# A change to a kernel

A Trainium2 kernel in raw Bass. Each change is traced through the code before it is run; then its result is given, and at the end why.

## The inputs

The reference program's inputs, by name, type and shape:

~~~text
x: float32 [16, 128, 128]
ctx_1024: float32 [16, 128, 128]
fside_BxS2_0: float32 [16, 128]
itok_BxS2_0_7: int32 [16, 128]
mask_BxS2_bf0: bool [16, 128]
L0_attn_w_qkv: float32 [128, 384]
L0_attn_w_out: float32 [128, 128]
L0_xattn_Wq: float32 [128, 128]
L0_xattn_Wk_b: float32 [8, 128, 128]
L0_xattn_Wv_b: float32 [8, 128, 128]
L0_xattn_Wo: float32 [128, 128]
L0_xattn_bo: float32 [128]
L0_ffn_in_proj_w: float32 [384, 128]
L0_ffn_in_proj_b: float32 [384]
L0_ffn_out_proj_w: float32 [128, 128]
L0_ffn_out_proj_b: float32 [128]
L0_ffn_ln1_g: float32 [128]
L0_ffn_ln1_b: float32 [128]
L0_ffn_ln2_g: float32 [128]
L0_ffn_ln2_b: float32 [128]
L0_ffn_wg: float32 [128, 8]
L0_ffn_w1: float32 [8, 128, 512]
L0_ffn_b1: float32 [8, 512]
L0_ffn_w2: float32 [8, 512, 128]
L0_ffn_b2: float32 [8, 128]
~~~

## The kernel

This version passes the check below. Parts that the changes do not touch are left out, as marked.

~~~python
import numpy as np
import concourse.bass as bass
from concourse import mybir
from contextlib import ExitStack
B, S, D = 16, 128, 128
H, HD = 16, 8
NBUCKET = 8
MH, MHD = 4, 32
E, FF = 8, 512
CAP = B * S // E
EPS = 1e-5
MASKED = float(2 ** 100)
QUADS = 4
T = 2 * B
PERIODS = range(-4, T + 6)
Y0_STATS, Y0_ROWS, Y0_TURN = 20, 21, 22
def live(t):
    return 0 <= t < T
SORT_TILES = 23
SORT_GROUP = 4
SORT_GROUPS = 6
SORT_FROM = 6
def sort_group(p):
    return p - SORT_FROM if 0 <= p - SORT_FROM < SORT_GROUPS else None
def tiles_of(i):
    return range(SORT_GROUP * i, min(SORT_GROUP * (i + 1), SORT_TILES))
def decoder_kernel(nc, x, ctx, fside, fsideT, itokT, pad, padT, w_qkv, w_out, wq, wkv, wo, bo,
# ... lines 28 to 31 left out
    ALU, ACT, AX = mybir.AluOpType, mybir.ActivationFunctionType, mybir.AxisListType
    FC = FF // 128
    nloads = [0]
    NPOS = S // B
    st = ExitStack()
    with st:
        def sb(name, shape, dt=f32):
            return st.enter_context(nc.sbuf_tensor(name, shape, dt))
        def sem(name):
            return st.enter_context(nc.semaphore(name))
        w_qkv_sb = sb("w_qkv_sb", [128, 3 * D])
        w_out_sb = sb("w_out_sb", [128, 2, D])
# ... lines 44 to 56 left out
        ident = sb("ident", [128, 128])
# ... lines 58 to 60 left out
        before = sb("before", [128, 128], bf16)
# ... lines 62 to 64 left out
        heads = sb("heads", [128, 2, QUADS])
# ... lines 66 to 89 left out
        xn = sb("xn", [128, D])
        xnT = sb("xnT", [128, S])
        kv_sb = sb("kv_sb", [128, B, 2 * D])
        mexp = sb("mexp", [128, E, D])
        qk_sb = sb("qk_sb", [128, 4, 2, S])
# ... lines 95 to 103 left out
        ofT = sb("ofT", [128, S])
        loop_room = p_sb[:, :, :, :, :].rearrange("p u j r k -> p (u j r k)")
        kTm, qTm = (loop_room[:, 1024 * i:1024 * (i + 1)].rearrange("p (u j k) -> p u j k", u=2, j=QUADS)
                    for i in range(2))
# ... lines 108 to 122 left out
        earlier = room[:, 6132:6196].rearrange("p (e f) -> p e f", e=NBUCKET)
# ... lines 124 to 145 left out
        def over_wkv(n, *dims):
            used[0] += n
            part = spare[:, used[0] - n:used[0]]
            return part.rearrange("p (a b) -> p a b", b=dims[0]) if dims else part
# ... lines 150 to 159 left out
        pick_bf = sb("pick_bf", [128, B, E], bf16)
        def kblk(rows, g, n):
            half = (kv_sb[rows, :, :].rearrange("p b n -> p (b n)"),
                    w1t_sb[rows, :, :, :].rearrange("p a b c -> p (a b c)"))[g // 8]\
                .rearrange("p (g j s) -> p g j s", g=B // 2, j=MH)
            return half[:, g % 8:g % 8 + n]
        ps = st.enter_context(nc.psum_tensor("ps", [128, 8, 512], f32))
        bank = [ps[:, i, :] for i in range(8)]
# ... lines 168 to 188 left out
        sT_done = [s["sT_0"], s["sT_1"], s["sT_2"], s["sT_3"]]
        block = st.enter_context(nc.Block())
        def bcast(v):
            return v.unsqueeze(2).broadcast_to([128, B, E])
        def group(g):
            return slice(32 * g, 32 * g + 32)
        def v_slots(t):
            pairs = vaug[:, t % 4, :, :].rearrange("p h c -> p (h c)").rearrange("p (m c) -> p m c", c=64)
            return bass.AP(pairs.tensor, pairs.offset, [list(pairs.ap[0]), [64, H // 2], [48, 2], [1, HD]])
        def keysT(t):
            return qk_sb[:, t % 4, 1, :]
        @block.sync
        def _(sp):
# ... lines 202 to 204 left out
            sp.dma_start(x_sb[:, 4:B, :], x[4:B].rearrange("b s d -> s b d")).then_inc(s["x_rest_in"], 16)
            sp.dma_start(w_out_sb[:, 0, :], w_out).then_inc(s["attn_w_in"], 16)
            sp.dma_start(ctx_sb[:, :, :], ctx.rearrange("b s d -> s b d")).then_inc(s["ctx_in"], 16)
            sp.wait_ge(s["zeros_ready"], 1)
# ... lines 209 to 214 left out
            sp.dma_start(wq_sb[:, :], wq).then_inc(s["xw_in"], 16)
            sp.dma_start(w_out_sb[:, 1, :], wo).then_inc(s["xw_in"], 16)
            sp.dma_start(bo_rows[:, :], bo.partition_broadcast(128)).then_inc(s["xw_in"], 16)
            loads = [(w1t_sb[:, :, :, :], w1t.rearrange("e (c p) d -> p e c d", p=128)),
# ... lines 219 to 230 left out
            def bucket_weights(i):
                for t in tiles_of(i):
                    e = sp.value_load(tile_bucket[0:1, t:t + 1], min_val=0, max_val=NBUCKET - 1)
                    sp.dma_start(wkv_sb[:, t % 8, :], wkv[bass.ds(e, 1), :, :].rearrange("o d n -> d (o n)"))\
                      .then_inc(wkv_in[i % 2], 16)
            def masks_to_rows(i):
                sp.wait_ge(s["xmask_ready"], 4 * i + 4)
                sp.wait_ge(s["xmaskT_ready"], 4 * i + 4)
                for a in range(2):
                    sp.dma_start(mask_rows[a, :, 4 * i:4 * i + 4, :], both_masks[:, a, 4 * i:4 * i + 4, :])\
                      .then_inc(s["masks_out"], 16)
            def masks_by_group(i):
                sp.wait_ge(s["masks_out"], 32 * i + 32)
                if i == 3:
                    for g in range(QUADS):
                        sp.wait_ge(sT_done[g], B + 4)
                for a in range(2):
                    rows = mask_rows[a, :, 4 * i:4 * i + 4, :].rearrange("(c r) b k -> r c (b k)", r=32)
                    for g in range(QUADS):
                        sp.dma_start(masks[i][group(g), a].rearrange("r c b k -> r c (b k)"), rows)\
                          .then_inc(masks_in[i], 16)
# ... lines 252 to 255 left out
            rows = ctx_sorted.rearrange("(t p) d -> p t d", p=128)
            sp.dma_start(srt[:, 0:SORT_GROUP, :], rows[:, 0:SORT_GROUP]).then_inc(s["sorted_in"], 16)
            sp.dma_start(srt[:, SORT_GROUP:SORT_TILES, :], rows[:, SORT_GROUP:]).then_inc(s["sorted_rest_in"], 16)
            for i in range(SORT_GROUPS):
                n = len(tiles_of(i))
                sp.wait_ge(s["kvs_copied"], 2 * i + 2)
                rows = kv_sorted[512 * i:512 * i + 128 * n].rearrange("(t p) n -> p t n", p=128)
                sp.dma_start(rows, kv_stage[:, i % 2, 0:n, :]).then_inc(kvs_stored[i % 2], 16)
                if i + 2 < SORT_GROUPS:
                    bucket_weights(i + 2)
# ... lines 266 to 283 left out
        def _(dve):
# ... lines 285 to 294 left out
            def negative_pick():
                dve.wait_ge(s["consts_in"], 48)
                dve.tensor_copy(negsel[:, :, :], heads[:, 1, :].unsqueeze(2).broadcast_to([128, QUADS, S]))\
                   .then_inc(s["ones_ready"], 1)
            def scale_wq():
                dve.wait_ge(s["wqkv_in"], 16)
                dve.tensor_scalar(w_qkv_sb[:, 0:D], w_qkv_sb[:, 0:D], HD ** -0.5, None, ALU.mult)\
                   .then_inc(s["wq_ready"], 1)
            def norm_stats(t):
                if t == 0:
                    dve.wait_ge(s["x_in"], 16)
                if t == 1:
                    dve.wait_ge(s["x_more_in"], 16)
                if t == 4:
                    dve.wait_ge(s["x_rest_in"], 16)
                if t >= B:
                    dve.wait_ge(s["resid_done"], t - B + 1)
                dve.bn_stats(stats[:, :], x_sb[:, t % B, :]).then_inc(s["bn_step"], 1)
            def norm_aggregate(t):
                dve.wait_ge(s["bn_step"], 2 * t + 1)
                if t >= 1:
                    dve.wait_ge(s["xn_ready"], t)
                dve.bn_aggr(mv[:, :], stats[:, :]).then_inc(s["bn_step"], 1)
            def norm_variance(t):
                dve.wait_ge(s["bn_step"], 2 * t + 2)
                if t >= 1:
                    dve.wait_ge(s["pow_done"], t)
                dve.tensor_scalar(veps[:, :], mv[:, 1:2], EPS, None, ALU.add).then_inc(s["veps_ready"], 1)
            def norm_rows(t):
                dve.wait_ge(s["pow_done"], t + 1)
                if t >= 1:
                    dve.wait_ge(s["xT_done"], t)
                dve.tensor_scalar(xn[:, :], x_sb[:, t % B, :], mv[:, 0:1], rstd[:, :],
                                  ALU.subtract, ALU.mult).then_inc(s["xn_ready"], 1)
            def spread(dst, rows):
                return dve.tensor_tensor(dst, rows.unsqueeze(1).broadcast_to([128, QUADS, S]),
                                         heads[:, 0, :].unsqueeze(2).broadcast_to([128, QUADS, S]), ALU.mult)
            def keys_by_head(t):
                if t == 0:
                    dve.wait_ge(s["consts_in"], 48)
                dve.wait_ge(s["qk_copied"], t + 1)
                if t >= 2:
                    dve.wait_ge(s["s_low"], 2 * t - 2)
                    dve.wait_ge(s["s_high"], 2 * t - 2)
                spread(kTm[:, t % 2, :, :], keysT(t)).then_inc(s["kTm_ready"], 1)
            def queries_by_head(t):
                dve.wait_ge(s["qk_copied"], t + 1)
                if t >= 2:
                    for g in range(QUADS):
                        dve.wait_ge(sT_done[g], t - 1)
                spread(qTm[:, t % 2, :, :], qk_sb[:, t % 4, 0, :]).then_inc(s["qTm_ready"], 1)
            def maxima(t):
                m4 = m_pad[:, :].rearrange("p (g c) -> p g c", c=32)
                if t >= 1:
                    dve.wait_ge(s["mT_done"], t)
                dve.wait_ge(s["s_low"], 2 * t + 2)
                dve.tensor_reduce(m4[:, 0:2, 0:QUADS], ps[:, 0:2, :].rearrange("p g (j k) -> p g j k", j=QUADS),
                                  AX.X, ALU.max).then_inc(s["max_low"], 1)
                dve.wait_ge(s["s_high"], 2 * t + 2)
                dve.tensor_reduce(m4[:, 2:4, 0:QUADS], ps[:, 2:4, :].rearrange("p g (j k) -> p g j k", j=QUADS),
                                  AX.X, ALU.max).then_inc(s["max_high"], 1)
            def divide(t):
                dve.wait_ge(s["oTT_done"], t + 1)
                o16 = bank[3][:, 0:2 * S].rearrange("p (h c) -> p h c", c=16)
                dve.reciprocal(rden[:, :], o16[:, :, HD]).then_inc(s["den_done"], 1)
                dve.wait_ge(s["den_done"], t + 1)
                if t >= 2:
                    dve.wait_ge(s["fT_done"], t - 1)
                dve.tensor_tensor(o_sb[:, t % 2, :].rearrange("p (h d) -> p h d", d=HD), o16[:, :, 0:HD],
                                  rden[:, :].unsqueeze(2).broadcast_to([128, H, HD]),
                                  ALU.mult).then_inc(s["o_ready"], 1)
            def residual(t):
                if t >= B:
                    dve.wait_ge(s["bo_added"], t - B + 1)
                dve.wait_ge(s["proj_done"], t + 1)
                rows = x_sb[:, t % B, :]
                dve.tensor_tensor(rows, rows, bank[2][:, 128:256], ALU.add).then_inc(s["resid_done"], 1)
            def bucket_hots():
                dve.wait_ge(s["sort_in"], 48)
                dve.tensor_copy(itok_f, itokT_i[:, :]).then_inc(s["sort_step"], 1)
                dve.wait_ge(s["sort_step"], 1)
                dve.tensor_tensor(hotT, itok_f.unsqueeze(2).broadcast_to([128, B, NBUCKET]),
                                  bucket_no.unsqueeze(1).broadcast_to([128, B, NBUCKET]), ALU.is_equal)\
                   .then_inc(s["counting"], 1)
                dve.wait_ge(s["counting"], 1)
                dve.tensor_reduce(over[:, :, 0], hotT.rearrange("p b e -> p e b"), AX.X, ALU.add)\
                   .then_inc(s["sort_step"], 1)
                dve.wait_ge(s["sort_step"], 2)
                dve.tensor_copy(bucket_sums, over[:, :, 0]).then_inc(s["counting"], 1)
            def bucket_slots():
                done = [2]
                def settle(ins):
                    done[0] += 1
                    ins.then_inc(s["sort_step"], 1)
                    dve.wait_ge(s["sort_step"], done[0])
                dve.wait_ge(s["counts_copied"], 1)
# ... lines 391 to 408 left out
            def pad_masks():
                dve.wait_ge(s["times_in"], 64)
                dve.tensor_scalar(negpad, pad_words[:, :, :].bitcast(mybir.dt.uint8), MASKED, -MASKED,
                                  ALU.mult, ALU.add).then_inc(s["negpad_ready"], 1)
                dve.tensor_scalar(negpadT[:, :], padT_words[:, :].bitcast(mybir.dt.uint8), MASKED, -MASKED,
                                  ALU.mult, ALU.add).then_inc(s["negpad_ready"], 1)
                dve.wait_ge(s["negpad_ready"], 2)
            def cross_masks(b):
                dve.scalar_tensor_tensor(xmask[:, b, :], tk[:, b, :], tq[:, b:b + 1], negpad[:, b, :],
                                         ALU.is_le, ALU.mult).then_inc(s["xmask_ready"], 1)
                dve.tensor_scalar(xmaskT[:, b, :], tk[:, b, :], tq[:, b:b + 1], negpadT[:, b:b + 1],
                                  ALU.is_ge, ALU.mult).then_inc(s["xmaskT_ready"], 1)
            def y0_stats(b):
                dve.wait_ge(s["resid_done"], B + b + 1)
                dve.bn_stats(st16[:, b, :], x_sb[:, b, :]).then_inc(s["st_step"], 1)
            def y0_variance(b):
                dve.wait_ge(s["st_step"], b + 1)
                dve.bn_aggr(mv16[:, b, :], st16[:, b, :]).then_inc(s["mv_step"], 1)
                dve.wait_ge(s["mv_step"], b + 1)
                dve.tensor_scalar(ve16[:, b:b + 1], mv16[:, b:b + 1, 1], EPS, None, ALU.add)\
                    .then_inc(s["ve_ready"], 1)
            def y0_rows(b):
                dve.wait_ge(s["rs_ready"], b + 1)
                dve.tensor_scalar(y0[:, b, :], x_sb[:, b, :], mv16[:, b, 0:1], rs16[:, b:b + 1],
                                  ALU.subtract, ALU.mult).then_inc(s["y0_ready"], 1)
            for p in PERIODS:
# ... lines 435 to 444 left out
                if live(p + 4) and p != -1:
                    norm_stats(p + 4)
                if live(p - 2):
                    divide(p - 2)
                if live(p + 4) and p != -1:
                    norm_aggregate(p + 4)
                    norm_variance(p + 4)
                if p == -4:
                    scale_wq()
                if live(p - 3):
                    residual(p - 3)
                if p == T:
                    dve.wait_ge(s["ffn_w_in"], 16 * nloads[0])
                    dve.tensor_scalar(inw_sb[:, 0:D], inw_sb[:, 0:D], -MHD ** -0.5, None, ALU.mult)\
                        .then_inc(s["w_ffq_ready"], 1)
                    dve.tensor_scalar(inb_col[:, 0:1], inb_col[:, 0:1], -MHD ** -0.5, None, ALU.mult)\
                        .then_inc(s["w_ffq_ready"], 1)
                if live(p + 1):
                    queries_by_head(p + 1)
                if 0 <= p - Y0_STATS < B:
                    y0_stats(p - Y0_STATS)
                if live(p + 4) and p != -1:
                    norm_rows(p + 4)
                if p == -3:
                    bucket_hots()
                if p == -2:
                    negative_pick()
                if p == -1:
                    bucket_slots()
                if 0 <= p - Y0_STATS < B:
                    y0_variance(p - Y0_STATS)
# ... lines 476 to 485 left out
            for i in range(4):
# ... lines 487 to 489 left out
                for j in range(MH - 1):
                    rows = slice(MHD * j, MHD * (j + 1))
                    dve.tensor_scalar(kblk(rows, 4 * i, 4)[:, :, j, :], quad[2 * (i % 2) + 1][rows],
                                      inb_col[rows, 1:2], None, ALU.add).then_inc(s["k_ready"], 1)
            def mha_sum(n):
                dve.wait_ge(s["f_exped"], n + 1)
                dve.tensor_reduce(dsum[:, n, :], p_sb[:, (n // 4) % 2, n % 4, :, :], AX.X, ALU.add)\
                    .then_inc(s["f_sum"], 1)
                dve.wait_ge(s["f_sum"], n + 1)
                dve.reciprocal(drec[:, n, :], dsum[:, n, :]).then_inc(s["f_drec"], 1)
# ... lines 500 to 506 left out
            def z_stats(b, k):
                dve.wait_ge(s["z_ready"], B * k + b + 1)
                dve.bn_stats(st16[:, b, :], z16[:, b, :]).then_inc(s["st_step"], 1)
            def pair_variance(b, k):
                dve.wait_ge(s["st_step"], B * (k + 1) + b + 1)
                for a in (b - 1, b):
                    dve.bn_aggr(mv16[:, a, :], st16[:, a, :]).then_inc(s["mv_step"], 1)
                dve.wait_ge(s["mv_step"], B * (k + 1) + b + 1)
                dve.tensor_scalar(ve16[:, b - 1:b + 1], mv16[:, b - 1:b + 1, 1], EPS, None, ALU.add)\
                    .then_inc(s["ve_ready"], 1)
            def z_scaled(b, k, scale):
                dve.wait_ge(s["mv_step"], B * (k + 1) + b + 1)
                dve.scalar_tensor_tensor(z16[:, b, :], z16[:, b, :], mv16[:, b, 0:1], scale, ALU.subtract, ALU.mult)\
                   .then_inc(s["w_ready"], 1)
            def z_rows(b, k, bias, dst, done):
                dve.wait_ge(s["rs_ready"], B + k * (B // 2) + b // 2 + 1)
                dve.wait_ge(s["w_ready"], B * k + b + 1)
                dve.scalar_tensor_tensor(dst[:, b, :], z16[:, b, :], rs16[:, b:b + 1], bias, ALU.mult, ALU.add)\
                   .then_inc(s[done], 1)
# ... lines 526 to 540 left out
            routed = [0]
            def route(ins):
                routed[0] += 1
                ins.then_inc(s["route_step"], 1)
                dve.wait_ge(s["route_step"], routed[0])
            logits = bank[6][:, 0:B * E].rearrange("p (b e) -> p b e", e=E)
# ... lines 547 to 562 left out
            for m in range(B + 5):
# ... lines 564 to 572 left out
                if 0 <= b < B:
                    dve.wait_ge(s["ffn_done"], b + 1)
                    dve.scalar_tensor_tensor(z16[:, b, :], bank[4 + b % 4][:, 0:D], gate[:, b:b + 1], y1[:, b, :],
                                             ALU.mult, ALU.add).then_inc(s["z_ready"], 1)
                if m >= 5:
                    z_rows(m - 5, 1, x_sb[:, m - 5, :], y0, "out_rows")
# ... lines 579 to 585 left out
        def _(pool):
            pool.wait_ge(s["ones_ready"], 2)
            def norm_power(t):
                pool.wait_ge(s["veps_ready"], t + 1)
                if t >= 1:
                    pool.wait_ge(s["xn_ready"], t)
                pool.tensor_tensor(rstd[:, :], veps[:, :], minus_half[:, :], ALU.pow)\
                    .then_inc(s["pow_done"], 1)
            def scatter_ctx(b):
                if b == 0:
                    pool.wait_ge(s["ctx_in"], 16)
                    pool.wait_ge(s["zero_rows"], 16)
                    pool.wait_ge(s["slots_ready"], 1)
                pool.indirect_dma_start(ctx_sorted[:, :], bass.IndirectOffsetOnAxis(slot_i[:, b:b + 1], 0),
                                        ctx_sb[:, b, :], None).then_inc(s["scattered"], 16)
            def gather_kv(b):
                if b == 0:
                    for done in kvs_stored:
                        pool.wait_ge(done, 8 * SORT_GROUPS)
                pool.indirect_dma_start(kv_sb[:, b, :], None, kv_sorted[:, :],
                                        bass.IndirectOffsetOnAxis(slot_i[:, b:b + 1], 0)).then_inc(kv_in[b // 2], 16)
            def v_place(t):
                pool.wait_ge(kv_in[(t - B) // 2], 32)
                pool.wait_ge(s["pv_done"], t - 2)
                pool.tensor_copy(v_slots(t), kv_sb[:, t - B, D:2 * D].rearrange("p (m w d) -> p m w d", w=2, d=HD))\
                    .then_inc(s["v_placed"], 1)
            def add_bo(t):
                if t == B:
                    pool.wait_ge(s["xw_in"], 48)
                pool.wait_ge(s["xn_ready"], t + 1)
                rows = x_sb[:, t % B, :]
                pool.tensor_tensor(rows, rows, bo_rows[:, :], ALU.add).then_inc(s["bo_added"], 1)
            def y0_power(b):
                pool.wait_ge(s["ve_ready"], b + 1)
                pool.tensor_tensor(rs16[:, b:b + 1], ve16[:, b:b + 1], half16[:, b:b + 1], ALU.pow)\
                    .then_inc(s["rs_ready"], 1)
# ... lines 622 to 644 left out
            pool.tensor_tensor(x_sb[:, :, :], x_sb[:, :, :], ln_rows[:, 3, :].unsqueeze(1).broadcast_to([128, B, D]),
                               ALU.add).then_inc(s["xb_ready"], 1)
            pool.wait_ge(s["f_xT_done"], B)
            pool.tensor_tensor(y0, y0, ob_rows[:, :].unsqueeze(1).broadcast_to([128, B, D]), ALU.add)\
# ... lines 649 to 655 left out
            def powers(k):
                for i in range(B // 2):
                    pool.wait_ge(s["ve_ready"], B + k * (B // 2) + i + 1)
                    pool.tensor_tensor(rs16[:, 2 * i:2 * i + 2], ve16[:, 2 * i:2 * i + 2], half16[:, 0:2], ALU.pow)\
                        .then_inc(s["rs_ready"], 1)
            powers(0)
            pool.wait_ge(s["crep_copied"], 1)
            pool.wait_ge(s["f_pT_done"], B)
            pool.tensor_tensor(cblk, crep[:, :].unsqueeze(1).broadcast_to([128, B, D]),
                               batchof[:, :].unsqueeze(2).broadcast_to([128, B, D]), ALU.mult)\
                                   .then_inc(s["cblk_ready"], 1)
            powers(1)
        @block.scalar
        def _(act):
            def turn_xn(t):
                act.wait_ge(s["xT_done"], t + 1)
                if t >= 4:
                    act.wait_ge(s["pv_done"], t - 3)
                if t >= 1:
                    act.wait_ge(s["qkv_done"], t)
                act.copy(xnT[:, :], bank[6 if t == 2 else 1][:, 256:384]).then_inc(s["xnT_copied"], 1)
            def turn_max(t):
                act.wait_ge(s["mT_done"], t + 1)
                if t >= 1:
                    for g in range(QUADS):
                        act.wait_ge(sT_done[g], t)
                act.copy(mT[:, :], bank[0][:, 0:128]).then_inc(s["mT_copied"], 1)
            def turn_heads(t):
                act.wait_ge(s["fT_done"], t + 1)
                if t >= 1:
                    act.wait_ge(s["proj_done"], t)
                act.copy(ofT[:, :], bank[2][:, 0:128]).then_inc(s["fT_copied"], 1)
            def exp_group(t, g):
                act.wait_ge(sT_done[g], t + 1)
                if g == 0 and t >= 2:
                    act.wait_ge(s["pv_done"], t - 1)
                act.activation(pT[:, t % 2, g, :, :], quad[4 + g], ACT.Exp).then_inc(s["exped"], 1)
            def copy_heads(t):
                act.wait_ge(s["pv_done"], t + 1)
                if t >= 2:
                    act.wait_ge(s["oTT_done"], t - 1)
                act.copy(oT[:, t % 2, :], bank[1][:, 0:2 * S]).then_inc(s["oT_copied"], 1)
            def copy_qk(t):
                act.wait_ge(s["qkv_done"], t + 1)
                if t >= 4:
                    act.wait_ge(s["qTm_ready"], t - 3)
                    act.wait_ge(s["kTm_ready"], t - 3)
                act.copy(qk_sb[:, t % 4, :, :], bank[5][:, 0:2 * S].rearrange("p (a k) -> p a k", a=2))\
                   .then_inc(s["qk_copied"], 1)
            def place_v(t):
                if t == 0:
                    act.wait_ge(s["ones_ready"], 7)
                if t >= 4:
                    act.wait_ge(s["pv_done"], t - 3)
                act.copy(v_slots(t), bank[5][:, 2 * S:3 * S].rearrange("p (m w d) -> p m w d", w=2, d=HD))\
                   .then_inc(s["v_copied"], 1)
            def copy_counts():
                act.wait_ge(s["counts_done"], 1)
                act.copy(counted, bank[7][:, 0:136]).then_inc(s["counts_copied"], 1)
            def copy_sorted(i):
                n = len(tiles_of(i))
                act.wait_ge(s["srtT_done"], i + 1)
                if i >= 1:
                    act.wait_ge(s["kvs_done"], 2 * i)
                act.copy(srtT[:, 0:n, :], quad[4][:, 0:n, :]).then_inc(s["srtT_copied"], 1)
            def kvs_copy(i):
                if i >= 2:
                    act.wait_ge(kvs_stored[i % 2], 16 * (i // 2))
                act.wait_ge(s["kvs_done"], 2 * i + 1)
                act.copy(kv_stage[:, i % 2, 0:2, :], bank[6].rearrange("p (t n) -> p t n", t=2))\
                   .then_inc(s["kvs_copied"], 1)
                act.wait_ge(s["kvs_done"], 2 * i + 2)
                n = len(tiles_of(i)) - 2
                act.copy(kv_stage[:, i % 2, 2:2 + n, :], bank[7].rearrange("p (t n) -> p t n", t=2)[:, 0:n])\
                   .then_inc(s["kvs_copied"], 1)
            def expert_copy(i):
                act.wait_ge(s["m_done"], i + 1)
                act.copy(mexp[:, 2 * i:2 * i + 2, :], quad[7][:, 0:2, :]).then_inc(s["m_copied"], 1)
            def y0T_copy(b):
                act.wait_ge(s["f_xT_done"], b + 1)
                act.copy(y0T.rearrange("p g (b j) -> p g b j", j=NPOS)[:, :, b, :],
                         bank[4][:, 0:128].rearrange("p (g j) -> p g j", j=NPOS)).then_inc(s["f_xT_copied"], 1)
            act.dma_start(ident[:, :], c_ident).then_inc(s["ident_in"], 16)
            act.dma_start(itokT_i[:, :], itokT).then_inc(s["sort_in"], 16)
            act.dma_start(sort_c[:, :], c_sort).then_inc(s["sort_in"], 16)
            act.dma_start(before[:, :], c_before).then_inc(s["sort_in"], 16)
            act.dma_start(heads[:, :, :], c_heads).then_inc(s["consts_in"], 16)
            act.dma_start(causal[:, :, :, :], c_causal).then_inc(s["consts_in"], 16)
            act.dma_start(ident_bf[:, :], c_ident_bf).then_inc(s["consts_in"], 16)
            for p in PERIODS:
                if live(p):
                    exp_group(p, 0)
                    exp_group(p, 1)
                if live(p - 1):
                    copy_heads(p - 1)
                if live(p - 3):
                    turn_heads(p - 3)
                if live(p + 3) and p != -1:
                    turn_xn(p + 3)
                if live(p + 1):
                    turn_max(p + 1)
                if sort_group(p) is not None:
                    copy_sorted(sort_group(p))
                if live(p):
                    exp_group(p, 2)
                    exp_group(p, 3)
                if live(p + 3) and p != -1:
                    copy_qk(p + 3)
                    if p + 3 < B:
                        place_v(p + 3)
                if p == -2:
                    copy_counts()
                    turn_xn(2)
                    copy_qk(2)
                    place_v(2)
                if sort_group(p) is not None:
                    kvs_copy(sort_group(p))
                if T - 3 <= p < T + 1:
                    expert_copy(p - (T - 3))
                if 0 <= p - Y0_TURN < B:
                    y0T_copy(p - Y0_TURN)
            act.wait_ge(s["ffn_w_in"], 16 * nloads[0])
            act.wait_ge(s["w_ffq_ready"], 2)
            for i in range(4):
                act.wait_ge(s["qk_done"], 2 * i + 1)
                act.activation(qT[:, 4 * i:4 * i + 4, :], quad[2 * (i % 2)], ACT.Identity, bias=inb_col[:, 0:1])\
                   .then_inc(s["qT_ready"], 1)
                rows = slice(MHD * (MH - 1), MHD * MH)
                act.wait_ge(s["qk_done"], 2 * i + 2)
                if i % 2 == 0:
                    act.wait_ge(s["kblk_zeroed"], i // 2 + 1)
                act.activation(kblk(rows, 4 * i, 4)[:, :, MH - 1, :], quad[2 * (i % 2) + 1][rows], ACT.Identity,
                               bias=inb_col[rows, 1:2]).then_inc(s["k_last_ready"], 1)
                act.wait_ge(s["v_done"], i + 1)
                act.copy(vM[:, 4 * i:4 * i + 4, :], quad[4 + i]).then_inc(s["v_ready"], 1)
            for m in range(B + 4):
                if m < B:
                    act.wait_ge(s["f_least_ready"], m + 1)
                    for r in range(QUADS):
                        ins = act.activation(p_sb[:, (m // 4) % 2, m % 4, r, :], quad[m % 4][:, r, :], ACT.Exp,
                                             bias=m_sb[:, (m // 4) % 2, m % 4, r:r + 1], scale=-1.0)
                    ins.then_inc(s["f_exped"], 1)
                n = m - 3
                if 0 <= n < B:
                    act.wait_ge(s["f_pT_done"], n + 1)
                    if n >= 8:
                        act.wait_ge(s["f_pv_done"], n - 7)
                    act.copy(pT[:, (n // 4) % 2, n % 4, :, :], quad[4 + n % 2]).then_inc(s["f_pT_copied"], 1)
                n = m - 4
                if n >= 0 and n % 4 == 3:
# ... lines 806 to 811 left out
            for b in range(B):
                act.wait_ge(s["y1T_done"], b + 1)
                act.copy(y1T[:, b, :], bank[4 + b % 2][:, 0:128]).then_inc(s["y1T_copied"], 1)
                if b in (1, 9):
                    half = b // 9
# ... lines 817 to 819 left out
                if b == 12:
                    act.wait_ge(s["crep_done"], 1)
                    act.copy(crep[:, :], bank[7][:, 0:128]).then_inc(s["crep_copied"], 1)
            act.wait_ge(s["shifted"], 1)
            act.activation(lg[:, :, :], r_a[:, :, :], ACT.Exp).then_inc(s["gexp_ready"], 1)
            act.wait_ge(s["keptT_done"], 1)
            act.copy(keptT_bf[:, :], bank[4][:, 0:128]).then_inc(s["keptT_copied"], 1)
            act.copy(keptT[:, :], bank[4][:, 0:128]).then_inc(s["keptT_copied"], 1)
        @block.tensor
        def _(pe):
            pe.wait_ge(s["ident_in"], 16)
            def turn_max(t):
                pe.wait_ge(s["max_low"], t + 1)
                pe.wait_ge(s["max_high"], t + 1)
                pe.transpose(bank[0][:, 0:128], m_pad[:, :], ident[:, :]).then_inc(s["mT_done"], 1)
            def turn_xn(t):
                pe.wait_ge(s["xn_ready"], t + 1)
                if t >= 3:
                    pe.wait_ge(s["max_low"], t - 1)
                elif t == 1:
                    pe.wait_ge(s["xnT_copied"], t)
                pe.transpose(bank[6 if t == 2 else 1][:, 256:384], xn[:, :], ident[:, :]).then_inc(s["xT_done"], 1)
            def turn_o(t):
                pe.wait_ge(s["oT_copied"], t + 1)
                pe.wait_ge(s["max_high"], min(t + 4, T))
                if t >= 1:
                    pe.wait_ge(s["o_ready"], t)
                for i in range(2):
                    mm = pe.transpose(bank[3][:, S * i:S * (i + 1)], oT[:, t % 2, S * i:S * (i + 1)], ident[:, :])
                mm.then_inc(s["oTT_done"], 1)
            def turn_heads(t):
                pe.wait_ge(s["o_ready"], t + 1)
                if t >= 1:
                    pe.wait_ge(s["resid_done"], t)
                pe.transpose(bank[2][:, 0:128], o_sb[:, t % 2, :], ident[:, :]).then_inc(s["fT_done"], 1)
            def causal_tiles(first, side):
                for c in range(QUADS):
                    for g in range(QUADS):
                        pe.matmul(quad[first + g][32 * c:32 * c + 32], ident_bf[group(g), group(g)],
                                  causal[group(g), side, c, :].unsqueeze(1).broadcast_to([32, QUADS, S]),
                                  start=True, stop=False, skip_group_check=True)
            def cross_tiles(first, side, b):
                for c in range(QUADS):
                    for g in range(QUADS):
                        pe.matmul(quad[first + g][32 * c:32 * c + 32], ident_bf[group(g), group(g)],
                                  masks[b // 4][group(g), side, c, b % 4, :].unsqueeze(1).broadcast_to([32, QUADS, S]),
                                  start=True, stop=False, skip_group_check=True)
            def scores_by_key(t):
                pe.wait_ge(s["qTm_ready"], t + 1)
                if t >= 1:
                    pe.wait_ge(s["exped"], 4 * t)
                if sort_group(t - 1) is not None:
                    pe.wait_ge(s["srtT_copied"], sort_group(t - 1) + 1)
                pe.wait_ge(s["qk_copied"], min(t + 3, T))
                pe.wait_ge(s["v_copied"], min(t + 3, B))
                if t == 0:
                    pe.wait_ge(s["counts_copied"], 1)
                if sort_group(t - 1) is not None:
                    pe.wait_ge(s["kvs_copied"], 2 * sort_group(t - 1) + 2)
                if t > T - 3:
                    pe.wait_ge(s["m_copied"], t - (T - 3))
                if t > Y0_TURN:
                    pe.wait_ge(s["f_xT_copied"], t - Y0_TURN)
                if t < B:
                    causal_tiles(4, 1)
                else:
                    cross_tiles(4, 1, t - B)
                for g in range(QUADS):
                    pe.matmul(quad[4 + g], keysT(t)[group(g)], qTm[group(g), t % 2, :, :],
                              start=False, stop=False, skip_group_check=True)
            def less_max(t):
                pe.wait_ge(s["mT_copied"], t + 1)
                if t == 0:
                    pe.wait_ge(s["ones_ready"], 8)
                for j in range(QUADS):
                    for g in range(QUADS):
                        mm = pe.matmul(quad[4 + g][:, j, :], negsel[group(g), j, :], mT[group(g), :],
                                       start=False, stop=True, skip_group_check=True)
                        if j == QUADS - 1:
                            mm.then_inc(sT_done[g], 1)
            def scores_by_query(t):
                pe.wait_ge(s["kTm_ready"], t + 1)
                if t == 0:
                    pe.wait_ge(s["consts_in"], 48)
                if t >= B:
                    pe.wait_ge(masks_in[(t - B) // 4], 128)
                for g in (0, 1, 3, 2):
                    if g == 0 and t >= 1:
                        pe.wait_ge(s["mT_copied"], t)
                    if g == 1:
                        pe.wait_ge(s["xnT_copied"], min(t + 2, T))
                        if t >= 3:
                            pe.wait_ge(s["oT_copied"], t - 2)
                    if g == 3 and t >= 4:
                        pe.wait_ge(s["o_ready"], t - 3)
                    if g == 2 and t >= 5:
                        pe.wait_ge(s["resid_done"], t - 4)
                if t < B:
                    causal_tiles(0, 0)
                else:
                    cross_tiles(0, 0, t - B)
                for g in range(QUADS):
                    pe.matmul(quad[g], qk_sb[group(g), t % 4, 0, :], kTm[group(g), t % 2, :, :],
                              start=False, stop=True, skip_group_check=True)\
                      .then_inc(s["s_low" if g < 2 else "s_high"], 1)
            def weighted_sum(t):
                pe.wait_ge(s["max_low"], min(t + 3, T))
                pe.wait_ge(s["exped"], 4 * t + 4)
                if t < B:
                    pe.wait_ge(s["v_copied"], t + 1)
                else:
                    pe.wait_ge(s["v_placed"], t - B + 1)
                if t >= 1:
                    pe.wait_ge(s["oT_copied"], t)
                for i in range(2):
                    for w in range(2):
                        for c in range(QUADS):
                            h = 8 * i + 2 * c + w
                            mm = pe.matmul(quad[1][32 * c:32 * c + 32, i, :], vaug[:, t % 4, h, :],
                                           pT[:, t % 2, h // 4, h % 4, :], start=(w == 0), stop=(w == 1),
                                           skip_group_check=True)
                mm.then_inc(s["pv_done"], 1)
            def project_qkv(t):
                pe.wait_ge(s["xnT_copied"], t + 1)
                if t >= 3:
                    pe.wait_ge(s["exped"], 4 * (t - 3) + 2)
                elif t >= 1:
                    pe.wait_ge(s["qk_copied"], t)
                    pe.wait_ge(s["v_copied"], t)
                if t % B == 0:
                    pe.wait_ge(s["wq_ready"], t // B + 1)
                if t < B:
                    for a in range(2):
                        pe.matmul(quad[5][:, a, :], w_qkv_sb[:, a * D:(a + 1) * D], xnT[:, :], start=True, stop=True)
                    mm = pe.matmul(quad[5][:, 2, :], xnT[:, :], w_qkv_sb[:, 2 * D:3 * D], start=True, stop=True)
                else:
                    pe.matmul(quad[5][:, 0, :], wq_sb[:, :], xnT[:, :], start=True, stop=True)
                    pe.wait_ge(kv_in[(t - B) // 2], 32)
                    mm = pe.transpose(quad[5][:, 1, :], kv_sb[:, t - B, 0:D], ident[:, :])
                mm.then_inc(s["qkv_done"], 1)
            def project_out(t):
                pe.wait_ge(s["fT_copied"], t + 1)
                if t == 0:
                    pe.wait_ge(s["attn_w_in"], 16)
                if t == B:
                    pe.wait_ge(s["xw_in"], 48)
                pe.matmul(bank[2][:, 128:256], ofT[:, :], w_out_sb[:, t // B, :], start=True, stop=True)\
                  .then_inc(s["proj_done"], 1)
            def count_buckets():
                pe.wait_ge(s["counting"], 2)
                pe.wait_ge(s["sort_in"], 48)
                pe.wait_ge(s["ones_ready"], 3)
                hots = hotT.rearrange("p b e -> p (b e)")
                pe.matmul(bank[7][:, 0:128], before[:, :], hots, start=True, stop=False, skip_group_check=True)
                for k in range(1, B):
                    pe.matmul(bank[7][:, k * NBUCKET:128], ones_bf[:, :], hots[:, 0:128 - k * NBUCKET],
                              start=False, stop=(k == B - 1), skip_group_check=True)
                pe.matmul(bank[7][:, 128:136], ones_bf[:, :], bucket_sums, start=True, stop=True,
                          skip_group_check=True).then_inc(s["counts_done"], 1)
            def turn_sorted(i):
                if i == 0:
                    pe.wait_ge(s["sorted_in"], 16)
                if i == 1:
                    pe.wait_ge(s["sorted_rest_in"], 16)
                pe.wait_ge(s["exped"], 4 * (i + SORT_FROM) + 1)
                for a, t in enumerate(tiles_of(i)):
                    mm = pe.transpose(quad[4][:, a, :], srt[:, t, :], ident[:, :])
                mm.then_inc(s["srtT_done"], 1)
            def sorted_kv(i, p):
                pe.wait_ge(s["srtT_copied"], i + 1)
                tiles = tiles_of(i)
                pe.wait_ge(wkv_in[i % 2], 16 * sum(len(tiles_of(n)) for n in range(i % 2, i + 1, 2)))
                for a, t in enumerate(tiles):
                    if a % 2 == 0:
                        pe.wait_ge(s["exped"], 4 * p + 3 + a // 2)
                    mm = pe.matmul(bank[6 + a // 2][:, (a % 2) * 2 * D:(a % 2 + 1) * 2 * D], srtT[:, a, :],
                                   wkv_sb[:, t % 8, :], start=True, stop=True)
                    if a % 2 or t == SORT_TILES - 1:
                        mm.then_inc(s["kvs_done"], 1)
            def experts(i, p):
                if i == 0:
                    pe.wait_ge(s["ffn_w_in"], 16 * nloads[0])
                else:
                    pe.wait_ge(s["m_copied"], i)
                pe.wait_ge(s["exped"], min(4 * p + 4, 4 * T))
                for e in range(2 * i, 2 * i + 2):
                    for c in range(FC):
                        mm = pe.matmul(quad[7][:, e % 2, :], w1t_sb[:, e, c, :], w2_sb[:, e, c, :],
                                       start=(c == 0), stop=(c == FC - 1))
                mm.then_inc(s["m_done"], 1)
            def y0T_turn(b, p):
                pe.wait_ge(s["y0_ready"], b + 1)
                pe.wait_ge(s["exped"], min(4 * p + 1, 4 * T))
                if b >= 1:
                    pe.wait_ge(s["f_xT_copied"], b)
                pe.transpose(bank[4][:, 0:128], y0[:, b, :], ident[:, :]).then_inc(s["f_xT_done"], 1)
            for p in PERIODS:
                if live(p):
                    scores_by_key(p)
                    less_max(p)
                if live(p + 3) and p != -1:
                    turn_xn(p + 3)
                if live(p - 1):
                    weighted_sum(p - 1)
                if live(p - 2):
                    turn_o(p - 2)
                if live(p - 3):
                    turn_heads(p - 3)
                if live(p + 1):
                    turn_max(p + 1)
                if sort_group(p) is not None:
                    turn_sorted(sort_group(p))
                if live(p - 3):
                    project_out(p - 3)
                if live(p + 3) and p != -1:
                    project_qkv(p + 3)
                if p == -2:
                    count_buckets()
                    turn_xn(2)
                if sort_group(p) is not None:
                    sorted_kv(sort_group(p), p)
                if T - 3 <= p < T + 1:
                    experts(p - (T - 3), p)
                if 0 <= p - Y0_TURN < B:
                    y0T_turn(p - Y0_TURN, p)
                if live(p + 2):
                    scores_by_query(p + 2)
                if p == -2:
                    project_qkv(2)
            pe.wait_ge(s["f_xT_copied"], B)
            pe.wait_ge(s["m_copied"], 4)
            pe.wait_ge(s["w_ffq_ready"], 2)
            pe.wait_ge(s["oT_copied"], T)
            pe.wait_ge(s["resid_done"], T)
            pe.wait_ge(s["o_ready"], T)
            pe.wait_ge(s["mT_copied"], T)
            pe.wait_ge(s["exped"], 4 * T)
            for i in range(4):
                if i >= 2:
# ... lines 1059 to 1061 left out
                for a in range(2):
                    pe.matmul(bank[2 * (i % 2) + a], inw_sb[:, a * D:(a + 1) * D], y0T[:, 4 * i:4 * i + 4, :],
                              start=True, stop=True).then_inc(s["qk_done"], 1)
                for g in range(4 * i, 4 * i + 4):
                    mm = pe.matmul(quad[4 + i][:, g % 4, :], y0T[:, g, :], inw_sb[:, 2 * D:3 * D],
# ... lines 1067 to 1072 left out
            for m in range(B + 4):
                if m < B:
# ... lines 1075 to 1078 left out
                    pe.matmul(quad[m % 4], qT[:, m, :], kblk(slice(0, 128), m, 1)[:, 0], start=False, stop=True,
                              skip_group_check=True).then_inc(s["f_s_done"], 1)
                n = m - 3
                if 0 <= n < B:
# ... lines 1083 to 1100 left out
            for m in range(B + 6):
# ... lines 1102 to 1120 left out
                if 0 <= b < B:
                    if b >= 2:
                        pe.wait_ge(s["y1T_copied"], b - 1)
                    pe.wait_ge(s["y1_ready"], b + 1)
                    pe.transpose(bank[4 + b % 2][:, 0:128], y1[:, b, :], ident[:, :]).then_inc(s["y1T_done"], 1)
                b = m - 6
                if b >= 0:
# ... lines 1128 to 1163 left out
def kernel(**inputs):
# ... lines 1165 to 1213 left out
    rows = _np.eye(E)[:, None, None, :] * _np.eye(E)[:, :, None, None]
    rows = _np.concatenate([rows, rows.sum(axis=1, keepdims=True)], axis=1)
# ... lines 1216 to 1218 left out
    args = {k: nc.dram_tensor(k, v.shape, _mybir.dt.from_np(v.dtype), kind="ExternalInput").ap()
            for k, v in arrays.items()}
    out = nc.dram_tensor("out", (B, S, D), _mybir.dt.float32, kind="ExternalOutput").ap()
    ctx_sorted = nc.dram_tensor("ctx_sorted", (SORT_TILES * S, D), _mybir.dt.float32, kind="Internal").ap()
    kv_sorted = nc.dram_tensor("kv_sorted", (SORT_TILES * S, 2 * D), _mybir.dt.float32, kind="Internal").ap()
    mask_rows = nc.dram_tensor("mask_rows", (2, S, B, S), _mybir.dt.bfloat16, kind="Internal").ap()
# ... lines 1225 to 1228 left out
~~~

## The check

Each version is built for the chip and then run in the instruction-level simulator with its race detector on. The run must end, and the outputs must be finite and agree with the reference within bounds. A version can fail by a data race, a semaphore race, a deadlock, NaN or inf, wrong values, a read of memory that it has not written, or a refusal by the build. The simulator fills memory that was never written with NaN and refuses most reads of bytes that still belong to an earlier tile. The race detector takes semaphore waits and drains, with what follows from them, as order. Queue order serves between TensorE's matmuls and transposes, except in the row-tile case below; on another engine it does not order a compute instruction's write after an earlier compute instruction's read, whatever the distance. It also counts as data races, when nothing orders them, two engines on one PSUM bank and 32-partition quadrant, reads included; two matmuls from different row tiles of one tiling mode into one bank and quadrant; and two Pool instructions in which different Q7 cores both read or both write the same 16 partitions, the cores being counted from each operand's start partition. A wait on an engine's compute instruction covers its earlier compute instructions. Most reads of SBUF or PSUM bytes last written under another tensor's name are refused, padding included.

## Change 1, to the kernel above

~~~diff
--- before.py
+++ after.py
@@ -337,12 +337,6 @@
                     dve.wait_ge(s["s_low"], 2 * t - 2)
                     dve.wait_ge(s["s_high"], 2 * t - 2)
                 spread(kTm[:, t % 2, :, :], keysT(t)).then_inc(s["kTm_ready"], 1)
-            def queries_by_head(t):
-                dve.wait_ge(s["qk_copied"], t + 1)
-                if t >= 2:
-                    for g in range(QUADS):
-                        dve.wait_ge(sT_done[g], t - 1)
-                spread(qTm[:, t % 2, :, :], qk_sb[:, t % 4, 0, :]).then_inc(s["qTm_ready"], 1)
             def maxima(t):
                 m4 = m_pad[:, :].rearrange("p (g c) -> p g c", c=32)
                 if t >= 1:
@@ -368,7 +362,7 @@
                     dve.wait_ge(s["bo_added"], t - B + 1)
                 dve.wait_ge(s["proj_done"], t + 1)
                 rows = x_sb[:, t % B, :]
-                dve.tensor_tensor(rows, rows, bank[2][:, 128:256], ALU.add).then_inc(s["resid_done"], 1)
+                dve.tensor_tensor(rows, rows, bank[5][:, 384:512], ALU.add).then_inc(s["resid_done"], 1)
             def bucket_hots():
                 dve.wait_ge(s["sort_in"], 48)
                 dve.tensor_copy(itok_f, itokT_i[:, :]).then_inc(s["sort_step"], 1)
@@ -459,8 +453,6 @@
                         .then_inc(s["w_ffq_ready"], 1)
                     dve.tensor_scalar(inb_col[:, 0:1], inb_col[:, 0:1], -MHD ** -0.5, None, ALU.mult)\
                         .then_inc(s["w_ffq_ready"], 1)
-                if live(p + 1):
-                    queries_by_head(p + 1)
                 if 0 <= p - Y0_STATS < B:
                     y0_stats(p - Y0_STATS)
                 if live(p + 4) and p != -1:
@@ -669,11 +661,9 @@
         def _(act):
             def turn_xn(t):
                 act.wait_ge(s["xT_done"], t + 1)
-                if t >= 4:
-                    act.wait_ge(s["pv_done"], t - 3)
                 if t >= 1:
                     act.wait_ge(s["qkv_done"], t)
-                act.copy(xnT[:, :], bank[6 if t == 2 else 1][:, 256:384]).then_inc(s["xnT_copied"], 1)
+                act.copy(xnT[:, :], bank[6 if t == 2 else 0][:, 128:256]).then_inc(s["xnT_copied"], 1)
             def turn_max(t):
                 act.wait_ge(s["mT_done"], t + 1)
                 if t >= 1:
@@ -697,11 +687,24 @@
                 act.copy(oT[:, t % 2, :], bank[1][:, 0:2 * S]).then_inc(s["oT_copied"], 1)
             def copy_qk(t):
                 act.wait_ge(s["qkv_done"], t + 1)
+                if t >= 6:
+                    act.wait_ge(s["resid_done"], t - 5)
                 if t >= 4:
                     act.wait_ge(s["qTm_ready"], t - 3)
                     act.wait_ge(s["kTm_ready"], t - 3)
                 act.copy(qk_sb[:, t % 4, :, :], bank[5][:, 0:2 * S].rearrange("p (a k) -> p a k", a=2))\
                    .then_inc(s["qk_copied"], 1)
+            def queries_by_head(t):
+                if t == 0:
+                    act.wait_ge(s["consts_in"], 48)
+                act.wait_ge(s["qk_copied"], t + 1)
+                if t >= 2:
+                    for g in range(QUADS):
+                        act.wait_ge(sT_done[g], t - 1)
+                for j in range(QUADS):
+                    ins = act.activation(qTm[:, t % 2, j, :], qk_sb[:, t % 4, 0, :], ACT.Identity,
+                                         scale=heads[:, 0, j:j + 1])
+                ins.then_inc(s["qTm_ready"], 1)
             def place_v(t):
                 if t == 0:
                     act.wait_ge(s["ones_ready"], 7)
@@ -745,13 +748,14 @@
             for p in PERIODS:
                 if live(p):
                     exp_group(p, 0)
+                if live(p + 3) and p != -1:
+                    turn_xn(p + 3)
+                if live(p):
                     exp_group(p, 1)
                 if live(p - 1):
                     copy_heads(p - 1)
                 if live(p - 3):
                     turn_heads(p - 3)
-                if live(p + 3) and p != -1:
-                    turn_xn(p + 3)
                 if live(p + 1):
                     turn_max(p + 1)
                 if sort_group(p) is not None:
@@ -770,6 +774,8 @@
                     place_v(2)
                 if sort_group(p) is not None:
                     kvs_copy(sort_group(p))
+                if live(p + 2):
+                    queries_by_head(p + 2)
                 if T - 3 <= p < T + 1:
                     expert_copy(p - (T - 3))
                 if 0 <= p - Y0_TURN < B:
@@ -831,6 +837,7 @@
             def turn_max(t):
                 pe.wait_ge(s["max_low"], t + 1)
                 pe.wait_ge(s["max_high"], t + 1)
+                pe.wait_ge(s["xnT_copied"], min(t + 3, T))
                 pe.transpose(bank[0][:, 0:128], m_pad[:, :], ident[:, :]).then_inc(s["mT_done"], 1)
             def turn_xn(t):
                 pe.wait_ge(s["xn_ready"], t + 1)
@@ -838,7 +845,7 @@
                     pe.wait_ge(s["max_low"], t - 1)
                 elif t == 1:
                     pe.wait_ge(s["xnT_copied"], t)
-                pe.transpose(bank[6 if t == 2 else 1][:, 256:384], xn[:, :], ident[:, :]).then_inc(s["xT_done"], 1)
+                pe.transpose(bank[6 if t == 2 else 0][:, 128:256], xn[:, :], ident[:, :]).then_inc(s["xT_done"], 1)
             def turn_o(t):
                 pe.wait_ge(s["oT_copied"], t + 1)
                 pe.wait_ge(s["max_high"], min(t + 4, T))
@@ -850,7 +857,7 @@
             def turn_heads(t):
                 pe.wait_ge(s["o_ready"], t + 1)
                 if t >= 1:
-                    pe.wait_ge(s["resid_done"], t)
+                    pe.wait_ge(s["fT_copied"], t)
                 pe.transpose(bank[2][:, 0:128], o_sb[:, t % 2, :], ident[:, :]).then_inc(s["fT_done"], 1)
             def causal_tiles(first, side):
                 for c in range(QUADS):
@@ -870,6 +877,8 @@
                     pe.wait_ge(s["exped"], 4 * t)
                 if sort_group(t - 1) is not None:
                     pe.wait_ge(s["srtT_copied"], sort_group(t - 1) + 1)
+                if t >= 4:
+                    pe.wait_ge(s["resid_done"], t - 3)
                 pe.wait_ge(s["qk_copied"], min(t + 3, T))
                 pe.wait_ge(s["v_copied"], min(t + 3, B))
                 if t == 0:
@@ -905,15 +914,14 @@
                     pe.wait_ge(masks_in[(t - B) // 4], 128)
                 for g in (0, 1, 3, 2):
                     if g == 0 and t >= 1:
+                        pe.wait_ge(s["xnT_copied"], min(t + 2, T))
                         pe.wait_ge(s["mT_copied"], t)
-                    if g == 1:
-                        pe.wait_ge(s["xnT_copied"], min(t + 2, T))
-                        if t >= 3:
-                            pe.wait_ge(s["oT_copied"], t - 2)
+                    if g == 1 and t >= 3:
+                        pe.wait_ge(s["oT_copied"], t - 2)
                     if g == 3 and t >= 4:
                         pe.wait_ge(s["o_ready"], t - 3)
                     if g == 2 and t >= 5:
-                        pe.wait_ge(s["resid_done"], t - 4)
+                        pe.wait_ge(s["fT_copied"], t - 4)
                 if t < B:
                     causal_tiles(0, 0)
                 else:
@@ -963,7 +971,10 @@
                     pe.wait_ge(s["attn_w_in"], 16)
                 if t == B:
                     pe.wait_ge(s["xw_in"], 48)
-                pe.matmul(bank[2][:, 128:256], ofT[:, :], w_out_sb[:, t // B, :], start=True, stop=True)\
+                pe.wait_ge(s["exped"], min(4 * t + 14, 4 * T))
+                if t >= 1:
+                    pe.wait_ge(s["resid_done"], t)
+                pe.matmul(bank[5][:, 384:512], ofT[:, :], w_out_sb[:, t // B, :], start=True, stop=True)\
                   .then_inc(s["proj_done"], 1)
             def count_buckets():
                 pe.wait_ge(s["counting"], 2)
@@ -1029,10 +1040,10 @@
                     turn_max(p + 1)
                 if sort_group(p) is not None:
                     turn_sorted(sort_group(p))
+                if live(p + 3) and p != -1:
+                    project_qkv(p + 3)
                 if live(p - 3):
                     project_out(p - 3)
-                if live(p + 3) and p != -1:
-                    project_qkv(p + 3)
                 if p == -2:
                     count_buckets()
                     turn_xn(2)
~~~

### Trace

1. The hunks, in order.
 - DVE `queries_by_head` goes, with its waits and its call.
 - `residual` reads `bank[5][:, 384:512]` instead of bank 2.
 - ACT `turn_xn` drops its `pv_done` wait and reads bank 0 (bank 6 for t=2), columns 128:256.
 - `copy_qk` gains `resid_done >= t-5` for t>=6.
 - ACT gains `queries_by_head`: four `Identity` activations, one `qTm_ready` increment, called for p+2 late in the period.
 - ACT `turn_xn` moves between `exp_group(p, 0)` and `exp_group(p, 1)`.
 - PE `turn_max` gains `xnT_copied`; PE `turn_xn` writes bank 0; `turn_heads` waits `fT_copied`.
 - `scores_by_key` gains `resid_done >= t-3`; `scores_by_query` waits are regrouped.
 - `project_out` writes bank 5 after new `exped` and `resid_done` waits, and is issued after `project_qkv`.

2. Bank 5 around `project_out`. At p=10 PE issues `scores_by_key(10)`, later `project_qkv(13)`, then `project_out(7)`. Does `exp_group(10, 1)` still read bank 5? `project_out(7)` waits `exped >= 4*7+14 = 42`, which is groups 0 and 1 of period 10. Closed. `project_qkv(13)` waits `4*10+2 = 42` as well.

3. Does ACT's `copy_qk(13)` read bank 5 while PE writes or DVE reads it? `qkv_done` alone would let it start beside `project_out(7)`. The new `resid_done >= 13-5 = 8` requires `residual(7)`, which waits `proj_done >= 8`. So the chain is matmul, DVE read, ACT read. The first `project_out` is at p=3, where `copy_qk(6)` waits `resid_done >= 1`; `copy_qk(5)` at p=2 has no partner. `place_v` comes after `copy_qk` on the same queue, so its dispatch also follows that wait.

4. The next PE write to bank 5 is `scores_by_key(11)`: it waits `resid_done >= 8`, `qk_copied >= 14` and `v_copied >= 14`. First trip t=4 waits `resid_done >= 1`. In the drain, `project_out(29)` at p=32 waits `min(130, 128) = 128`, `project_out(30)` waits `resid_done >= 30`, and the tail waits `resid_done >= T`. The start flag of `project_out` clears written bits over the bank's quadrants but not the data, as the Trainium skill's PSUM page says; the Q, K and V products are already complete, so nothing accumulates there afterwards.

5. Bank 0 for xn. At p=10 `turn_xn(13)` waits `max_low >= 12`, so `maxima(11)` has finished reading banks 0 and 1. The mT copy for t=10 was awaited by `scores_by_query(11)` through `mT_copied >= 11`. Next PE write is `turn_max(11)`, which waits `xnT_copied >= 14`: the ACT copy of xn 13 is over. Then `scores_by_query(12)` waits `xnT_copied >= 14` and `mT_copied >= 12` before its tiles, so DVE's next read also follows ACT's reads.

6. First trips: the xnT wait in `scores_by_query` now sits under `t >= 1`. Can `scores_by_query(0)` at p=-2 hit bank 0 during the copy of xn 1? PE issues `turn_xn(1)`, `project_qkv(1)`, `turn_xn(2)`, `scores_by_query(0)`; `project_qkv(1)` waits `xnT_copied >= 2`. That line closes it. xn 2 uses bank 6; `scores_by_key(0)` waits `qk_copied >= 3`, behind it. `turn_max(0)` waits 3, reached by `turn_xn(2)` on ACT at p=-2. At p=28 and beyond the caps are T.

7. Bank 1 no longer carries xn. `weighted_sum` keeps `max_low` and `oT_copied`, and `scores_by_query` keeps `oT_copied >= t-2`. The removed `pv_done` protected an ACT read of bank 1 only; xnT itself is guarded by `qkv_done >= t`, and vaug by `place_v`'s own wait.

8. Bank 2 now holds the head transpose only. `turn_heads(7)` waits `fT_copied >= 7`; `scores_by_query(12)` waits `fT_copied >= 8`, the copy of heads 7. DVE's `maxima` on bank 2 precedes via `turn_o`'s `max_high`. Bank 2 holds.

9. `queries_by_head` on ACT. Operands: `qk_sb` and `heads` in SBUF, scale a [128,1] pointer operand, which the ScalarE page allows; `heads` takes the default f32. `Identity` with scale `heads[:, 0, j:j+1]` gives the same product as the removed `spread`. All four j slices are written, and a wait on the fourth covers the first three. `consts_in >= 48` comes before the first read of `heads`, and `qk_copied >= t+1` orders the read after ACT's own copy.

10. Overwrites by it. At p=0 `queries_by_head(2)` rewrites slot 0, read by `scores_by_key(0)`; it waits `sT_done[g] >= 1` from `less_max(0)`, behind those reads on PE. `copy_qk(4)` rewrites `qk_sb` slot 0 after `qTm_ready >= 1` and `kTm_ready >= 1`. PE's reads of that slot precede `project_qkv(4)`, whose `qkv_done` it waits. Calls run p=-2 (t=0) to p=29 (t=31): 32 increments, each ahead of its `scores_by_key`.

11. Lost implication: `qTm_ready` used to carry DVE progress past `residual(p-4)`. Who needed it? Bank 5 now has its explicit wait. DVE's own reuse rests elsewhere: rden on `oTT_done` after `o_ready`, stats on `bn_step`, xn on `xT_done`, kTm on `s_low` and `s_high`. No printed line leans on the old implication.

12. Deadlock at p=10. ACT `turn_xn(13)` needs PE `turn_xn(13)`, which needs `xn_ready >= 14` (DVE p=9) and `max_low >= 12`. Then `exp_group(10, 1)` only needs `less_max(10)`, already issued. PE reaches `project_qkv(13)` and `project_out(7)`; the latter needs `fT_copied >= 8`, from ACT before `turn_max`. DVE `residual(7)` follows, freeing `copy_qk(13)`. The kvs copies and `sorted_kv` sit after this on both engines. `divide(8)` before `residual(7)` needs `turn_o(8)`, earlier on PE.

13. Where do `keys_by_head` and `maxima` stand on DVE? Their calls are in left-out lines 435 to 444. Of the `keys_by_head` calls, `scores_by_query(p+2)` needs only `keys_by_head(p+2)`, whose `copy_qk(p+2)` was freed one period earlier. A call for p+3 ahead of `residual(p-3)` would form a cycle, but no printed line requires that. Likewise `project_qkv(16)` now precedes `project_out(10)` and waits `kv_in[0]` and `wq_ready >= 2`; the Pool loop and the second `wq_ready` increment are left out, so they stay open and are not counted as faults.

14. Weighing: no printed access is unordered and no printed cycle appears. The riskiest new access is `residual`'s read of bank 5 beside ACT's `copy_qk`, closed by `act.wait_ge(s["resid_done"], t - 5)`. The remaining doubt is a cycle through unseen DVE or Pool placement. The forecast is a pass.

Verdict before the run: it passes the check (chance of passing: 82 in 100).

### Result

The version passed the check. It also gave the right result on a Trainium2 chip.

## Why change 1 passed

A near version failed with a data race:

~~~text
PsumBankConflict: PSUM bank conflict (core 0): Activation READ(ps) and the earlier DVE READ(ps) both use PSUM bank 5, partitions 0-31, and nothing orders them: the earlier instruction is DVE instruction #79 and engine Activation is only synchronized with DVE instructions through #72.
Prior Instruction I-677 : DVE TensorTensor wait:S[proj_done]>=1 out=[dt.float32@x_sb_set:[[2048, 128], [1, 128]]] in=[dt.float32@x_sb_set:[[2048, 128], [1, 128]], dt.float32@ps_set+2944:[[4096, 128], [1, 128]]] op=AluOpType.add  update:S[resid_done]++1
[cut]
~~~

From that version to this one:

~~~diff
--- before.py
+++ after.py
@@ -689,5 +689,5 @@
                 act.wait_ge(s["qkv_done"], t + 1)
                 if t >= 6:
-                    act.wait_ge(s["proj_done"], t - 5)
+                    act.wait_ge(s["resid_done"], t - 5)
                 if t >= 4:
                     act.wait_ge(s["qTm_ready"], t - 3)
~~~

The most fragile place is bank 5. `residual` now reads `bank[5][:, 384:512]` on VectorE, while `copy_qk` and `place_v` read columns 0:384 of the same bank on ScalarE. The columns are disjoint, but the rule goes by bank and 32-partition quadrant, reads included. The stated check and the Trainium skill's PSUM page agree on this; the page measured the error for a ScalarE read against a VectorE read.

`act.wait_ge(s["resid_done"], t - 5)` keeps them apart. The first `project_out` is at p=3, where `copy_qk(6)` waits for `resid_done >= 1`, so `residual(0)` has finished reading. `place_v(6)` follows on the same queue.

The near version waited for `proj_done` there. That count shows only that the projection matmul has written; it is the same count that releases `residual`, so both readers could start together. Its message names exactly this: I-677 waits `S[proj_done]>=1`, reads `ps_set+2944` (5 × 512 + 384) and updates `resid_done`, while an Activation read of bank 5 is ordered with DVE only through #72, not #79. The Activation instruction is not named; it is likely `copy_qk(6)`.

The other handovers hold too: `project_out` waits for `exped`, and `scores_by_key` waits for `resid_done >= t-3` before overwriting the bank.

The trace in hindsight. The forecast was right. Step 3 decided it: it found the ACT read beside `residual`, gave the chain "matmul, DVE read, ACT read", and placed the first meeting at p=3 with `copy_qk(6)`. Step 14 named the same line, whose weakening the near run punished. Recounting finds the waits and counts right. One sentence of step 8 is false as worded: bank 2 does not hold "the head transpose only", since `scores_by_query` still writes score tiles to `quad[2]` and `maxima` reads them. Only the projection left that bank, and the waits that the step lists do cover the scores. Step 13 rested on left-out lines: the places of `keys_by_head` and `maxima`, the Pool loop, and the second `wq_ready` increment. It left them open rather than guessing. The pass settles that none of them closes a cycle in this version.

To carry over. When a matmul result moves into a PSUM bank that another engine also reads, check that the second reader waits for the first reader's completion, not for the matmul's alone, unless the matmul itself waited for the first reader: disjoint columns of one bank and quadrant still conflict, even between two reads.
